# A change to a kernel

A Trainium2 kernel in raw Bass. Each change is traced through the code before it is run; then its result is given, and at the end why.

## The inputs

From the reference program:

~~~python
kernel_name = 'mk_sandwich_d1_jaxref_r8_e04fa8'
_drawn_inputs = setup_inputs
def setup_inputs(seed: int=0):
    np.random.seed(seed)
    _w = jnp.asarray
    def _L0_attn_setup():
        import jax, jax.numpy as jnp
        import numpy as np
        DIM = 256
        HIDDEN = 256
        HEADS = 4
        HD = HIDDEN // HEADS
        EPS = 1e-06
        BATCH = 4
        SEQ = 256
        key = jax.random.key(seed)
        k0, k1, k2, k3 = jax.random.split(key, 4)
        s = 0.02
        x = jax.random.normal(k0, (BATCH, SEQ, DIM), dtype=jnp.float32)
        W_in = jax.random.normal(k1, (HIDDEN, DIM), dtype=jnp.float32) * s
        W_gate = jax.random.normal(k2, (4 * HIDDEN, HIDDEN), dtype=jnp.float32) * s
        b_gate = jnp.zeros((4 * HIDDEN,), dtype=jnp.float32)
        rms_w = jnp.ones((HD,), dtype=jnp.float32)
        W_out = jax.random.normal(k3, (DIM, HIDDEN), dtype=jnp.float32) * s
        return {'x': x, 'W_in': W_in, 'W_gate': W_gate, 'b_gate': b_gate, 'rms_w': rms_w, 'W_out': W_out}
    _L0_attn_in = _L0_attn_setup()
    def _L0_ffn_setup():
        import jax, jax.numpy as jnp
        import numpy as np
        ALPHA = 1.702
        LIMIT = 7.0
        TOP_K = 4
        B, S, H = (1, 128, 256)
        E, D = (16, 256)
        key = jax.random.key(seed)
        ks = jax.random.split(key, 7)
        s = 0.02
        return {'hidden_states': jax.random.normal(ks[0], (B, S, H), dtype=jnp.float32), 'router_weight': jax.random.normal(ks[1], (E, H), dtype=jnp.float32) * s, 'router_bias': jax.random.normal(ks[2], (E,), dtype=jnp.float32) * s, 'gate_up_proj': jax.random.normal(ks[3], (E, H, 2 * D), dtype=jnp.float32) * s, 'gate_up_proj_bias': jax.random.normal(ks[4], (E, 2 * D), dtype=jnp.float32) * s, 'down_proj': jax.random.normal(ks[5], (E, D, H), dtype=jnp.float32) * s, 'down_proj_bias': jax.random.normal(ks[6], (E, H), dtype=jnp.float32) * s}
    _L0_ffn_in = _L0_ffn_setup()
    _d = {'L0_attn_x': _L0_attn_in['x'], 'L0_attn_W_in': _L0_attn_in['W_in'], 'L0_attn_W_gate': _L0_attn_in['W_gate'], 'L0_attn_b_gate': _L0_attn_in['b_gate'], 'L0_attn_rms_w': _L0_attn_in['rms_w'], 'L0_attn_W_out': _L0_attn_in['W_out'], 'L0_ffn_router_weight': _L0_ffn_in['router_weight'], 'L0_ffn_router_bias': _L0_ffn_in['router_bias'], 'L0_ffn_gate_up_proj': _L0_ffn_in['gate_up_proj'], 'L0_ffn_gate_up_proj_bias': _L0_ffn_in['gate_up_proj_bias'], 'L0_ffn_down_proj': _L0_ffn_in['down_proj'], 'L0_ffn_down_proj_bias': _L0_ffn_in['down_proj_bias']}
    _x0 = _d['L0_attn_x']
    _d['L0_attn_x'] = jax.random.normal(jax.random.fold_in(jax.random.key(seed), 1), (16, 256, 256), dtype=_x0.dtype)
    del _x0
    return _d
def setup_inputs(seed=0):
    import zlib
    import numpy as np
    out = dict(_drawn_inputs(seed))
    spreads = {'L0_attn_b_gate': (0.0, 0.1), 'L0_attn_rms_w': (1.0, 0.2)}
    factors = {}
    for name, (base, spread) in spreads.items():
        noise = np.random.default_rng([zlib.crc32(name.encode()), seed]).standard_normal(out[name].shape)
        drawn = base * np.exp(spread * noise) if base else spread * noise
        out[name] = jnp.asarray(drawn.astype(out[name].dtype))
    for name, factor in factors.items():
        out[name] = (out[name] * factor).astype(out[name].dtype)
    return out
~~~

## The kernel

This version passes the check below. Parts that the changes do not touch are left out, as marked.

~~~python
import concourse.bass as bass
from concourse import mybir
from contextlib import ExitStack
import math
import numpy as np
P = 128
BATCH, SEQ, DIM = 16, 256, 256
TOKENS = BATCH * SEQ
HEADS, HD = 4, 64
PAIRS = 2
KT = DIM // P
BLK = 512
BT = BLK // P
NBLK = TOKENS // BLK
# ... lines 15 to 17 left out
E, TOPK, FF = 16, 4, 256
# ... lines 19 to 21 left out
ZROWS = TOKENS * TOPK
TILES = (ZROWS + E * (P - 1)) // P
UN = 8
YU = 12
ARENA = 15136
MU = 16
NB = 3
NX = 3
A_LAG, D_LAG = 3, 4
HELD = 12
EARLY = 48
PADS_AT = 24
EARLY_AT = 4
# ... lines 35 to 41 stand in the diff
LN_EPS, RMS_EPS = 1e-5, 1e-6
MAGIC = float(0x5F1FFFF9)
ROOT_A, ROOT_B = 0.375 * 0.703952253, 0.375 * 0.703952253 * 2.38924456
SUMS = 2
PART = 1024
PARTS_GU, PARTS_DN = E * KT * 2 * FF // PART, E * KT * DIM // PART
PARTS = PARTS_GU + PARTS_DN
GU0 = PARTS_DN + 1
SLOTS = PARTS + 2
# ... lines 51 to 57 stand in the diff
X_BITS, A_BITS = 11, 9
C_IDENT, C_HALF, C_IOTA, C_BASE, C_DEST, C_SEL = 0, 128, 130, 146, 162, 178
C_PAD = C_SEL + 8 * P
C_SPARE = C_PAD + 2 * E
C_LEN = C_SPARE + 2 * SPARE
DUMP0 = TOKENS
B_TRI, B_ONE = 0, 128
B_LEN = 256
def constants():
    c = np.zeros((P, C_LEN), np.float32)
    p = np.arange(P)
    c[:, C_IDENT:C_IDENT + P] = np.eye(P)
    c[:, C_HALF:C_HALF + 2] = (p[:, None] // HD) == np.arange(2)
# ... lines 71 to 99 left out
def build(nc, x, w_in, w_gate, b_gate, rms_w, w_out, w_router, b_router, w_gu, b_gu, w_dn, b_dn,
# ... lines 101 to 108 left out
    with ctx:
# ... lines 110 to 133 left out
        PS = ctx.enter_context(nc.psum_tensor("PS", [P, 8, 512], f32))
# ... lines 135 to 140 left out
        def cut(n, parts=P):
            lo = at[0]
            at[0] += n
            assert at[0] <= ARENA
# ... lines 145 to 156 left out
        x2T = yn_flat.rearrange("p (k t) -> p k t", k=KT)
        WoT = cut(PAIRS * DIM).rearrange("p (k g) -> p k g", k=PAIRS)
        WrT = cut(KT * E).rearrange("p (k g) -> p k g", k=KT)
# ... lines 160 to 180 left out
        sT = [W[0:E, (SUMS * NBLK * PART + g * BLK):(SUMS * NBLK * PART + (g + 1) * BLK)] for g in range(NBLK)]
        z, z2 = [[W[:, n * PART:(n + 1) * PART].rearrange("p (u d) -> p u d", u=BT) for n in range(a * NBLK, (a + 1) * NBLK)]
                 for a in range(SUMS)]
        sat = [0]
        def tiny(n, dt=f32, parts=P):
            lo = sat[0]
            sat[0] += n
            assert sat[0] <= 1024
            v = small[0:parts, lo:lo + n]
            return v if dt == f32 else v.bitcast(dt)
        bG = tiny(CHUNKS)
        rmsw = tiny(1)
        r_sub = tiny(E)
        mv1 = tiny(NTILE * 2).rearrange("p (j s) -> p j s", s=2)
        r1 = tiny(NTILE)
        nv, na, nb_, ny = tiny(NTILE), tiny(NTILE), tiny(NTILE), tiny(NTILE)
        st2 = tiny(BT * 6).rearrange("p (j s) -> p j s", s=6)
        mv2 = tiny(BT * 2).rearrange("p (j s) -> p j s", s=2)
        mv3 = tiny(BT * 2).rearrange("p (j s) -> p j s", s=2)
        mr1 = tiny(NTILE)
        rs = tiny(BT + BT * HEADS + BT)
        r2, mr2, mr3 = tiny(BT), tiny(BT), tiny(BT)
# ... lines 203 to 209 stand in the diff
        st4 = tiny(2 * BT * 6).rearrange("p (j s) -> p j s", s=6)
        mv4 = tiny(2 * BT * 2).rearrange("p (j s) -> p j s", s=2)
        r4, mr4 = [[tiny(2 * BT) for _ in range(2)] for _ in range(2)]
        slot = [tiny(BT * TOPK, i32) for _ in range(2)]
        cnt_i = tiny(E, i32)
        ends, rise = tiny(E), tiny(E)
        taken = tiny(E + 1)
        from_row, row_sum = tiny(1), tiny(1)
        cols = tiny(2)
        ssq = tiny(PARTS)
        peak, peak_all, expo = tiny(1), tiny(1), tiny(1, i32)
        w_scale = [tiny(1), tiny(1)]
        gu_one, gu_inv, act_scale, y_inv = tiny(1), tiny(1), tiny(1), tiny(1)
# ... lines 223 to 229 left out
        before = sb("before", [P, E], bf16)
# ... lines 231 to 238 left out
        blk_in = [sem(f"blk_in{b}") for b in range(NBLK)]
# ... lines 240 to 252 left out
        x2_ready, x2T_mm, x2T_ready = sem("x2_ready"), sem("x2T_mm"), sem("x2T_ready")
        log_mm, wdiff, wexp_ready = sem("log_mm"), sem("wdiff"), sem("wexp_ready")
        chosen_ready, rank_mm, before_ready = sem("chosen_ready"), sem("rank_mm"), sem("before_ready")
        slot_ready = sem("slot_ready")
        rows_sent = [sem(f"rows_sent{b}") for b in range(2)]
        v_link = sem("v_link")
# ... lines 259 to 268 left out
        z2_in = [sem(f"z2_in{n}") for n in range(NBLK)]
# ... lines 270 to 276 left out
        def steps(step):
            for s in range(NBLK + 2):
                step(s)
# ... lines 280 to 285 left out
        def held(table, top, eng, first, n):
            _, values = nc.values_load_multi_w_load_instructions(
                table[0:1, ds(first, n)], engines=[eng], min_val=0, max_val=top,
# ... lines 289 to 294 left out
        def tiles(step, eng=None, name=None):
            known = []
            for j in range(TILES + D_LAG):
# ... lines 298 to 302 left out
                if name:
                    step(j, known[j] if j < TILES else None, known[j - D_LAG] if j >= D_LAG else None)
                else:
                    step(j)
# ... lines 307 to 312 left out
        def on(s0, lag):
            return 0 <= s0 - lag < NBLK
        @block.sync
        def _(sp):
# ... lines 317 to 327 left out
            sp.dma_start(WrT[:, 0, :], w_router[:, 0, :]).then_inc(s_w, 16)
            sp.dma_start(WrT[0:P - 1, 1, :], w_router[0:P - 1, 1, :]).then_inc(s_w, 16)
            sp.dma_start(WrT[P - 1:P, 1, :], b_router[P - 1:P, :]).then_inc(s_w, 16)
# ... lines 331 to 334 left out
            sp.dma_start(r_sub, w_router[P - 1:P, KT - 1, :].to_broadcast([P, E])).then_inc(s_w, 16)
# ... lines 336 to 361 left out
            for b in range(XRING + 1, NBLK):
                ring_x(b)
            sp.wait_ge(zero_ready, 1)
            for a in range(SUMS):
                sp.dma_start(sums[a][0:TOKENS, :].rearrange("(n p) d -> p n d", p=P),
                             zero[:, :].unsqueeze(1).to_broadcast([P, NTILE, DIM])).then_inc(zero_sent, 16)
            spare = routed[PAD0:PAD0 + SPARE * P, :].rearrange("(k p) d -> p k d", p=P)
            sp.dma_start(spare[:, :, 0:ROW - 2], K[:, C_PAD - DIM:C_SPARE - 2].unsqueeze(1).to_broadcast([P, SPARE, ROW - 2])).then_inc(pad_sent, 16)
            sp.dma_start(spare[:, :, ROW - 2:ROW], K[:, C_SPARE:C_LEN].rearrange("p (k d) -> p k d", d=2)).then_inc(pad_sent, 16)
            for t in range(NBLK - XRING, NBLK):
# ... lines 372 to 377 left out
            sp.wait_ge(gate_mm, NBLK * CHUNKS)
            rows_at, pairs_at = [], []
            for j in range(TILES):
                h, at, left = part(j)
                if at == 0:
# ... lines 383 to 385 left out
                    for lane in range(2):
                        sp.wait_ge(rows_sent[lane], 16 * (BT * TOPK // 2) * (NBLK if h else EARLY_AT + 1))
                if len(rows_at) == j:
                    top = PAD0 + (SPARE - 1) * P
                    rows_at += held(tab_row[h], top, mybir.EngineType.SP, at, min(HELD, left))
                    pairs_at += held(tab_m[h], top * (ROW // 2) + DIM // 2 + E - 1, mybir.EngineType.SP, at, min(HELD, left))
# ... lines 392 to 402 left out
            for g in range(NBLK):
                sp.dma_start(z[g], sums[0][BLK * g:BLK * (g + 1), :].rearrange("(u p) d -> p u d", p=P)).then_inc(blk_in[g], 16)
                sp.dma_start(z2[g], sums[1][BLK * g:BLK * (g + 1), :].rearrange("(u p) d -> p u d", p=P)).then_inc(z2_in[g], 16)
            sp.wait_ge(out_sent, 16 * NBLK)
        @block.tensor
        def _(pe):
            mm = nc.tensor.matmul
            pe.wait_ge(s_gate, 16 * 2)
            for n in range(2):
                for m in range(KT):
                    for k in range(KT):
                        last = mm(PS[:, 2 * n + m, :], WiT[:, k, m * P:(m + 1) * P],
                                  WgT[:, k, n * 512:(n + 1) * 512], start=(k == 0), stop=(k == KT - 1))
                    last.then_inc(wc_mm, 1)
            def keep_busy(count, bank):
                for _ in range(count):
                    mm(PS[:, bank, 0:B_LEN], triB, KB[:, :], start=True, stop=True)
            def transposes_x(t):
                pe.wait_ge(xn_ready, t + 1)
                for k in range(KT):
                    for j in range(BT):
                        last = nc.tensor.transpose(PS[:, k, j * P:(j + 1) * P], xn[:, j, k * P:(k + 1) * P], ident)
                    last.then_inc(xT_mm, 1)
            def gates(t, c):
                if t or c >= 2:
                    pe.wait_ge(gate_act, 8 * t + (c - 1))
                for k in range(KT):
                    if c == 0:
                        pe.wait_ge(xT_ready, 2 * t + (k + 1))
                    last = mm(PS[:, 2 + c % 2, :], WcT[:, k, c * P:(c + 1) * P], xT[:, k, :],
# ... lines 433 to 440 stand in the diff
                        last = mm(PS[:, 6, HEADS * j + 2 * q:HEADS * j + 2 * q + 2], csq[:, q, j * P:(j + 1) * P],
                                  K[:, C_HALF:C_HALF + 2], start=True, stop=True)
                last.then_inc(ms_mm, 1)
            def rms_transpose(t):
                pe.wait_ge(rms_ready, t + 1)
                nc.tensor.transpose(PS[0:BT * HEADS, 6, P:2 * P], rs[:, BT:BT + BT * HEADS], ident).then_inc(rT_mm, 1)
# ... lines 447 to 454 stand in the diff
                        lo = C_SEL + (j * PAIRS + q) * P
                        last = mm(PS[:, 4 + q, j * P:(j + 1) * P], K[0:BT * HEADS, lo:lo + P], rT,
                                  start=True, stop=True)
                last.then_inc(rb_mm, 1)
            def out_product(t):
                pe.wait_ge(h_ready, t + 1)
                for j in range(BT):
                    for q in range(PAIRS):
                        last = mm(PS[:, 4 + j // 2, (j % 2) * DIM:(j % 2 + 1) * DIM], hT[:, q, j * P:(j + 1) * P],
                                  WoT[:, q, :], start=(q == 0), stop=(q == PAIRS - 1))
                last.then_inc(y_mm, 1)
            def transposes_x2(t):
                pe.wait_ge(x2_ready, t + 1)
                for k in range(KT):
                    for j in range(BT):
# ... lines 470 to 484 stand in the diff
                pe.wait_ge(chosen_ready, t + 1)
                pe.wait_ge(before_ready, t + 1)
                R = PS[:, 7, 256:256 + BT * E].rearrange("p (j e) -> p j e", e=E)
                if t == EARLY_AT:
                    mm(PS[:, 7, 448:448 + E], oneB, before[:, :], start=True, stop=False)
                    mm(PS[:, 7, 448:448 + E], oneB, chosen[:, 0, :], start=False, stop=False)
                    for j in range(1, BT):
                        mm(PS[:, 7, 448:448 + E], oneB, chosen[:, j, :], start=False, stop=(j == BT - 1))
                mm(R, triB, chosen[:, :, :], start=True, stop=False)
                mm(R, oneB, before[:, :].unsqueeze(1).to_broadcast([P, BT, E]), start=False, stop=False)
                for j in range(BT - 1):
                    last = mm(R[:, j + 1:BT, :], oneB,
                              chosen[:, j:j + 1, :].to_broadcast([P, BT - 1 - j, E]),
                              start=False, stop=(j == BT - 2))
                last.then_inc(rank_mm, 1)
            def peaks(n):
                pe.wait_ge(peak_ready, n + 1)
                nc.tensor.transpose(PS[:, 7, 320:320 + P], spread, ident).then_inc(peak_mm, 1)
            def table_rows(h):
                pe.wait_ge(cols_ready, h + 1)
                n = LATE if h else EARLY
                for i in range(2):
                    last = mm(PS[0:1, 2, P + i * P:P + i * P + n], cols[:, i:i + 1], K[:, C_IDENT:C_IDENT + n],
                              start=True, stop=True)
                last.then_inc(tab_mm, 1)
            def step(s):
                new, mid, old = on(s, 0), on(s, 1), on(s, 2)
                for c in range(CHUNKS):
                    if (s, c) == (NBLK, 2):
# ... lines 514 to 539 stand in the diff
            transposes_x(0)
            pe.wait_ge(kb_ready, 1)
            steps(step)
            pe.wait_ge(low_done, PARTS)
            def row_transposes(j):
                pe.wait_ge(x_in[j % UN], 16 * (j // UN + 1))
                if j >= 1:
                    pe.wait_ge(xq_ready, j)
                for k in range(2 * KT):
                    last = nc.tensor.transpose(xT16[:, k * P:(k + 1) * P], xrow[j % UN][:, k * P:(k + 1) * P], ident16[:, :])
                last.then_inc(x_mm, 1)
            def gate_up(j, e):
                acc = PS[:, acc_bank(j), :]
# ... lines 553 to 556 left out
                for k in range(KT):
                    hi, lo = [w[:, h * PART + k * 2 * FF:h * PART + (k + 1) * 2 * FF] for h in range(2)]
                    mm(acc, xq[j % NX][:, k, :], hi, start=(k == 0), stop=False)
                    mm(acc, xq[j % NX][:, k, :], lo, start=False, stop=False)
                    last = mm(acc, xq[j % NX][:, KT + k, :], hi, start=False, stop=(k == KT - 1))
# ... lines 562 to 568 left out
            def down(j, e):
# ... lines 570 to 574 left out
                for k in range(KT):
                    hi, lo = [w[:, h * PART // 2 + k * DIM:h * PART // 2 + (k + 1) * DIM] for h in range(2)]
                    mm(acc, ah[j % 2][:, k, :], hi, start=(k == 0), stop=False)
                    mm(acc, ah[j % 2][:, k, :], lo, start=False, stop=False)
                    last = mm(acc, al[j % 2][:, k, :], hi, start=False, stop=(k == KT - 1))
                last.then_inc(y2_mm, 1)
            def tile_step(j, new, old):
# ... lines 582 to 585 left out
                if j >= D_LAG:
                    down(j - D_LAG, old)
                if j < TILES:
                    gate_up(j, new)
                if j == COUNT_AT:
                    pe.wait_ge(before_ready, NBLK + 1)
                    mm(PS[:, 2, 0:E], oneB, before[:, :], start=True, stop=True).then_inc(cnt_mm, 1)
# ... lines 593 to 603 left out
            def biases(g):
# ... lines 605 to 607 left out
                for u in range(BT):
                    last = mm(PS[:, 2 * (g % 3) + u // 2, (u % 2) * DIM:(u % 2 + 1) * DIM],
# ... lines 610 to 615 left out
            for g in range(NBLK):
                biases(g)
                if g + 2 < NBLK:
                    transpose_weights(g + 2)
        @block.scalar
        def _(act):
# ... lines 622 to 652 left out
            def norm_x1(t):
                act.wait_ge(r3_ready, t + 1)
                if t:
                    act.wait_ge(lo_ready, t)
                for j in range(BT):
                    last = nc.scalar.activation(x2[:, j, 0:DIM - 1], block_x(t)[:, j, 0:DIM - 1],
                                                ACT.Identity, bias=mr3[:, j:j + 1], scale=rs[:, j:j + 1])
                last.then_inc(x2_ready, 1)
            def row_high(t):
                if t < 2:
                    act.wait_ge((bias_out, nrow_out)[t], 16)
                act.wait_ge(x2_ready, t + 1)
                if t >= 2:
                    for lane in range(2):
                        act.wait_ge(rows_sent[lane], 16 * (BT * TOPK // 2) * (t - 1))
                copy(rows16[t % 2][:, :, 0:DIM], x2, scale=float(2 ** X_BITS)).then_inc(hi_ready, 1)
            def square(t):
                act.wait_ge(cell_ready, t + 1)
                if t:
                    act.wait_ge(y_mm, t)
                nc.scalar.activation(csq, cell, ACT.Square).then_inc(csq_ready, 1)
            def rms_row(t):
                act.wait_ge(rT_mm, t + 1)
                copy(rT, PS[0:BT * HEADS, 6, P:2 * P]).then_inc(rT_ready, 1)
            def tanh_c(t):
                act.wait_ge(cn_ready, t + 1)
                nc.scalar.activation(cn, cn, ACT.Tanh, scale=rmsw).then_inc(tanh_ready, 1)
            def norm_y(t):
                act.wait_ge(r2_ready, t + 1)
                if t:
                    act.wait_ge(log_mm, t)
                for j in range(BT):
                    last = nc.scalar.activation(yn[:, j, :], PS[:, 4 + j // 2, (j % 2) * DIM:(j % 2 + 1) * DIM],
                                                ACT.Identity, bias=mr2[:, j:j + 1], scale=r2[:, j:j + 1])
                last.then_inc(yn_ready, 1)
            def evac_x2(t):
                for k in range(KT):
                    act.wait_ge(x2T_mm, 2 * t + (k + 1))
                    copy(x2T[:, k, :], PS[:, k, :]).then_inc(x2T_ready, 1)
            def weights_exp(t):
                act.wait_ge(wdiff, t + 1)
                nc.scalar.activation(wexp, wexp, ACT.Exp).then_inc(wexp_ready, 1)
# ... lines 695 to 714 left out
            def weight_work(s, c):
                for n, at in enumerate(SQUARE_AT):
                    if at == (s, c):
                        squares(n)
                for n, at in enumerate(CONV_DN + CONV_GU):
                    if at == (s, c):
                        high(n)
            def step(s):
                new, mid, old = on(s, 0), on(s, 1), on(s, 2)
                for c in range(CHUNKS):
                    if c == 4 and old:
                        evac_x2(s - 2)
                    if c == 4 and mid:
                        tanh_c(s - 1)
                    if c == 0 and mid:
                        square(s - 1)
# ... lines 731 to 733 left out
                    if new:
                        gate_chunk(s, c)
                    if c == CHUNKS - 1 and mid:
                        norm_y(s - 1)
                    if c == CHUNKS - 1 and old:
                        row_high(s - 2)
                    if c == 1 and on(s, -1):
                        act.wait_ge(r1_ready, (1, 2, 3, 3, 3, 4, 5, 6)[s + 1])
                        norm_x(s + 1)
                    if c == 3 and mid:
                        rms_row(s - 1)
                    if c == 3 and old:
                        norm_x1(s - 2)
# ... lines 747 to 757 stand in the diff
                    act.wait_ge(gu_mm, j + 1 - NX)
                copy(xq[j % NX].rearrange("p k t -> p (k t)"), xT16).then_inc(xq_ready, 1)
            def tile_step(j):
                if j + 1 < TILES:
                    evac_row(j + 1)
                if 0 <= j - A_LAG < TILES:
                    t = j - A_LAG
                    act.wait_ge(aT_mm, t + 1)
                    copy(ah[t % 2], PS[:, 4 + t % 2, 0:FF].rearrange("p (k t) -> p k t", k=KT),
                         scale=act_scale).then_inc(ah_ready, 1)
                if j >= D_LAG:
                    t = j - D_LAG
                    u = t % YU
# ... lines 771 to 792 left out
            for g in range(NBLK):
                norm_z(g)
                if g + 4 < NBLK:
                    evac_weights(g + 4)
        @block.gpsimd
        def _(pool):
# ... lines 799 to 802 left out
            def scatter(t):
                b = t % 2
                per = BT * TOPK // 2
                pool.wait_ge(slot_ready, t + 1)
# ... lines 807 to 815 left out
            for e in range(E):
# ... lines 817 to 819 left out
                pool.dma_start(W[:, (GU0 + 1 + e) * PART:(GU0 + 2 + e) * PART].rearrange("p (k x) -> p k x", k=KT),
                               neg_mem[e:e + 1, :].unsqueeze(1).to_broadcast([P, KT, 2 * FF]),
                               accum_op=ALU.add).then_inc(minus_done, 16)
            for t in range(NBLK - 1):
                scatter(t)
            def last_row(jk):
                t = NBLK - 1
                if jk == 0:
                    pool.wait_ge(slot_ready, t + 1)
# ... lines 829 to 844 left out
            pool.wait_ge(x1_sent, 16 * NBLK)
            for g in range(NBLK):
# ... lines 847 to 849 left out
        def _(dve):
# ... lines 851 to 882 left out
            v.tensor_tensor(WrT[:, 0, :], WrT[:, 0, :], r_sub, ALU.subtract).then_inc(wr_ready, 1)
            v.tensor_tensor(WrT[0:P - 1, 1, :], WrT[0:P - 1, 1, :], r_sub[0:P - 1, :], ALU.subtract).then_inc(wr_ready, 1)
# ... lines 885 to 897 left out
            def scan(t):
                dve.wait_ge(gate_act, 8 * t + 4)
                L(v.tensor_tensor(g_i, g_i, g_c, ALU.mult))
                dve.sem_inc(u_ready, 1)
                dve.wait_ge(f_ready, t + 1)
                for q in range(PAIRS):
                    for b in range(BLK // SEQ):
                        w = slice(b * SEQ, (b + 1) * SEQ)
                        last = v.tensor_tensor_scan(cell[:, q, w], g_f[:, q, w], g_i[:, q, w], 0.0,
                                                    ALU.mult, ALU.add)
                last.then_inc(cell_ready, 1)
# ... lines 909 to 917 left out
            def residual(t):
                dve.wait_ge(yn_ready, t + 1)
                L(v.tensor_tensor(block_x(t), block_x(t), yn, ALU.add))
                stats(lambda j: block_x(t)[:, j, :], mv3, LN_EPS)
            def block_norms(t, mid, old, ahead):
                if not old:
                    L(v.memset(nv[:, 0:BT], 1.0))
                if ahead:
                    L(v.tensor_scalar(nv[:, BT + BT * HEADS:2 * BT + BT * HEADS], mv1[:, BT * ahead:BT * (ahead + 1), 1],
                                      LN_EPS, None, ALU.add))
                if mid:
                    dve.wait_ge(ms_mm, t + 1)
                    L(v.tensor_scalar(nv[:, BT:BT + BT * HEADS], PS[:, 6, 0:BT * HEADS], 1.0 / HD, RMS_EPS,
                                      ALU.mult, ALU.add))
                    def done(ins):
                        ins.then_inc(rms_ready, 1)
                        dve.wait_ge(rms_ready, t + 1)
                    w = BT + BT * HEADS + (BT if ahead else 0)
                    newton(w, rs[:, 0:w], done)
                else:
                    newton(BT, rs[:, 0:BT])
                if old:
                    v.scalar_tensor_tensor(mr3, mv3[:, :, 0], -1.0, rs[:, 0:BT], ALU.mult, ALU.mult).then_inc(r3_ready, 1)
                if ahead:
                    n = slice(BT * ahead, BT * (ahead + 1))
                    L(v.tensor_copy(r1[:, n], rs[:, BT + BT * HEADS:2 * BT + BT * HEADS]))
                    v.scalar_tensor_tensor(mr1[:, n], mv1[:, n, 0], -1.0, r1[:, n], ALU.mult, ALU.mult).then_inc(r1_ready, 1)
            def y_stats(t):
                dve.wait_ge(y_mm, t + 1)
                stats(lambda j: PS[:, 4 + j // 2, (j % 2) * DIM:(j % 2 + 1) * DIM], mv2, 4 * LN_EPS)
            def y_norm(done=r2_ready):
                a, b, y, x = na[:, 0:BT], nb_[:, 0:BT], ny[:, 0:BT], nv[:, 0:BT]
                L(v.tensor_scalar(y.bitcast(i32), x.bitcast(i32), -0.5, MAGIC, ALU.mult, ALU.add))
                L(v.tensor_tensor(a, y, y, ALU.mult))
                L(v.scalar_tensor_tensor(b, a, -ROOT_A, x, ALU.mult, ALU.mult))
                L(v.scalar_tensor_tensor(y, b, ROOT_B, y, ALU.add, ALU.mult))
                L(v.tensor_tensor(a, y, y, ALU.mult))
                L(v.scalar_tensor_tensor(b, a, 64.0 / 9, x, ALU.mult, ALU.mult))
                L(v.scalar_tensor_tensor(a, b, -10.0 / 3, b, ALU.add, ALU.mult))
                L(v.scalar_tensor_tensor(r2, a, 5.0, y, ALU.add, ALU.mult))
                v.scalar_tensor_tensor(mr2, mv2[:, :, 0], -1.0, r2, ALU.mult, ALU.mult).then_inc(done, 1)
            def scale_cell(t):
                dve.wait_ge(rb_mm, t + 1)
                v.tensor_tensor(cn, cell, PS[:, 4:6, :], ALU.mult).then_inc(cn_ready, 1)
            def hidden(t):
                dve.wait_ge(tanh_ready, t + 1)
                v.scalar_tensor_tensor(hT, g_o[t % 2], 1.0, cn, ALU.add, ALU.mult).then_inc(h_ready, 1)
            JK = [P, BT, TOPK, E]
# ... lines 966 to 977 stand in the diff
                    v.tensor_reduce(chosen[:, :, :], oh[:, :, :, :].rearrange("p j k e -> p j e k"), AX,
                                    ALU.add).then_inc(chosen_ready, 1)
            def row_low(t):
                dve.wait_ge(hi_ready, t + 1)
                v.scalar_tensor_tensor(rows16[t % 2][:, :, DIM:2 * DIM], x2, float(2 ** X_BITS),
                                       rows16[t % 2][:, :, 0:DIM], ALU.mult, ALU.subtract).then_inc(lo_ready, 1)
            def row_tails(t):
                Wb = Wd[:, ds(BT * t, BT), :]
                tails = rows[t % 2][:, :, DIM:ROW].rearrange("p j (e two) -> p j e two", two=2)
                v.tensor_scalar(tails[:, :, :, 0].bitcast(i32), dest.unsqueeze(2).to_broadcast([P, BT, E]),
                                float(BLK * t), None, ALU.add)
                dve.wait_ge(wexp_ready, t + 1)
                dve.wait_ge(chosen_ready, t + 1)
                L(v.tensor_tensor(wexp, wexp, chosen[:, :, :], ALU.mult))
                L(v.tensor_reduce(wsum, wexp, AX, ALU.add))
                L(v.reciprocal(wsum, wsum))
                L(v.tensor_tensor(Wb, wexp, wsum.unsqueeze(2).to_broadcast([P, BT, E]), ALU.mult))
                L(v.tensor_scalar(tails[:, :, :, 1], Wb, 0.5, None, ALU.mult))
            def slots(t):
                dve.wait_ge(rank_mm, t + 1)
                L(v.tensor_tensor(slot_e[:, :, :], PS[:, 7, 256:256 + BT * E].rearrange("p (j e) -> p j e", e=E),
                                  K[:, C_BASE:C_BASE + E].unsqueeze(1).to_broadcast([P, BT, E]), ALU.add))
                if t == EARLY_AT:
                    L(v.tensor_copy(cnt_i, PS[:, 7, 448:448 + E]))
                L(v.tensor_tensor(prod[:, :, :, :], oh[:, :, :, :],
                                  slot_e[:, :, :].unsqueeze(2).to_broadcast(JK), ALU.mult))
                with nc.allow_low_precision("one term of a sum is not zero, and it is an integer"):
                    v.tensor_reduce(slot[t % 2].rearrange("p (j k) -> p j k", k=TOPK), prod[:, :, :, :], AX,
                                    ALU.add).then_inc(slot_ready, 1)
                L(v.tensor_reduce(mstep[:, :], chosen[:, :, :].rearrange("p j e -> p e j"), AX, ALU.add))
                v.tensor_tensor(before[:, :], before[:, :], mstep[:, :], ALU.add).then_inc(before_ready, 1)
            def peak_row(which):
                lo, hi = ((0, PARTS_GU), (PARTS_GU, PARTS))[which]
                dve.wait_ge(squared, 1 + (PARTS_DN if which else PARTS))
                L(v.tensor_reduce(peak, ssq[:, lo:hi], AX, ALU.max))
                v.tensor_copy(spread, peak.to_broadcast([P, P])).then_inc(peak_ready, 1)
# ... lines 1014 to 1037 left out
            lows = [0]
            def low():
                n = lows[0]
                lows[0] += 1
                dve.wait_ge(high_done, n + 1)
                hi, lo = halves(order(n))
                e = 2 if order(n) >= PARTS_GU else 1
                v.scalar_tensor_tensor(lo, source(order(n)).rearrange("p (e x) -> p e x", e=e), w_scale[e - 1],
                                       hi, ALU.mult, ALU.subtract).then_inc(low_done, 1)
            def table_cols(h):
# ... lines 1048 to 1050 left out
                if h:
                    L(v.tensor_tensor(full, full, taken[:, 0:E], ALU.subtract))
# ... lines 1053 to 1067 left out
            def left_over():
# ... lines 1069 to 1071 left out
                L(v.tensor_tensor(taken[:, 1:E], ends[:, 1:E], ends[:, 0:E - 1], ALU.subtract))
                L(v.tensor_tensor(rise, taken[:, 1:E + 1], taken[:, 0:E], ALU.subtract))
# ... lines 1074 to 1076 left out
            def table_ints(h):
                n = LATE if h else EARLY
                row_at, e_at = [PS[0:1, 2, P + i * P:P + i * P + n] for i in range(2)]
                dve.wait_ge(tab_mm, h + 1)
                v.tensor_copy(tab_e[h][:, :], e_at)
                L(v.tensor_scalar(e_base[:, 0:n], e_at, float(DIM // 2), None, ALU.add))
                v.tensor_copy(tab_row[h][:, :], row_at)
                v.scalar_tensor_tensor(tab_m[h][:, :], row_at, float(ROW // 2), e_base[:, 0:n], ALU.mult,
                                       ALU.add).then_inc(tab_ready, 1)
            def step(s):
                mid, old = on(s, 1), on(s, 2)
                if mid:
                    scan(s - 1)
                if s == 1:
                    peak_row(1)
                if s == 4:
                    scales(0)
                if old:
# ... lines 1095 to 1101 stand in the diff
                    dve.wait_ge(blk_in[ahead], 16)
                    stats_x(ahead)
                if mid or old:
                    block_norms(s - 1, mid, old, ahead)
                if s == 1:
# ... lines 1107 to 1147 stand in the diff
                                       act_scale, ah[j % 2], ALU.mult, ALU.subtract).then_inc(al_ready, 1)
            def tile_step(j):
                if 0 <= j - A_LAG < TILES:
                    a_low(j - A_LAG)
                if j < TILES:
                    b = j % NB
                    acc = PS[:, acc_bank(j), :]
                    dve.wait_ge(sg_ready, j + 1)
                    L.send(v.tensor_scalar(up[j % 2], acc[:, FF:2 * FF], gu_hi, gu_lo, ALU.min, ALU.max))
                    L(v.scalar_tensor_tensor(glu[j % 2], sg[b], 1.0, acc[:, 0:FF], ALU.add, ALU.mult))
                    v.scalar_tensor_tensor(act_[b], glu[j % 2], glu_hi, up[j % 2], ALU.min, ALU.mult).then_inc(act_ready, 1)
                if j == COUNT_AT:
                    dve.wait_ge(cnt_mm, 1)
# ... lines 1161 to 1163 left out
                if j == COUNT_AT + 3:
                    table_ints(1)
# ... lines 1166 to 1190 left out
            for p in range(NBLK // 2):
# ... lines 1192 to 1227 left out
~~~

## The check

Each version is built for the chip and then run in the instruction-level simulator with its race detector on. The run must end, and the outputs must be finite and agree with the reference within bounds. A version can fail by a data race, a semaphore race, a deadlock, NaN or inf, wrong values, a read of memory that it has not written, or a refusal by the build. The simulator fills memory that was never written with NaN and refuses most reads of bytes that still belong to an earlier tile.

## Change 1, to the kernel above

~~~diff
--- before.py
+++ after.py
@@ -35,7 +35,6 @@
 COUNT_AT = 8
 LATE = TILES - EARLY
 SPARE = TILES - ZROWS // P
-STEADY = 4
 LIMIT, ALPHA = 7.0, 1.702
 GLU_TOP = LIMIT * (1.0 + math.tanh(LIMIT * ALPHA / 2))
 EXP_LOW = 40
@@ -51,7 +50,7 @@
 XRING = 5
 CONV_DN = ((1, 4), (1, 6), (2, 2), (2, 4), (2, 6), (3, 2), (3, 4), (3, 6))
 CONV_GU = ((4, 4), (4, 6), (5, 2), (5, 4), (5, 6), (6, 2), (6, 4), (6, 6), (7, 2), (7, 4), (7, 6),
-           (8, 0), (8, 2), (8, 4), (8, 5), (8, 6))
+           (8, 0), (8, 1), (8, 2), (8, 3), (9, 0))
 SQUARE_AT = (((0, 4),) * 2 + ((0, 5),) * 2 + ((0, 6),) * 2 + ((0, 7),) * 2
              + ((1, 2), (1, 3), (1, 3), (1, 5), (1, 5), (1, 7), (1, 7))
              + ((2, 0),) + ((2, 4),) * 3 + ((2, 5),) + ((3, 0),) + ((3, 4),) * 3)
@@ -203,7 +202,7 @@
         rT = tiny(P, parts=BT * HEADS)
         top = tiny(BT * 8).rearrange("p (j s) -> p j s", s=8)
         topi = tiny(BT * 8, u32).rearrange("p (j s) -> p j s", s=8)
-        logit = PS[:, 7, 0:BT * E].rearrange("p (j s) -> p j s", s=E)
+        logit = [PS[:, 7 if t < NBLK - 1 else 3, 0:BT * E].rearrange("p (j s) -> p j s", s=E) for t in range(NBLK)]
         wexp = tiny(BT * E).rearrange("p (j s) -> p j s", s=E)
         wsum = tiny(BT)
         dest = K[:, C_DEST:C_DEST + BT]
@@ -433,8 +432,7 @@
                               start=(k == 0), stop=(k == KT - 1))
                 last.then_inc(gate_mm, 1)
             def mean_square(t):
-                if not STEADY <= t + 1 < NBLK:
-                    keep_busy(8, 6)
+                keep_busy(8, 6)
                 pe.wait_ge(csq_ready, t + 1)
                 for j in range(BT):
                     for q in range(PAIRS):
@@ -447,8 +445,7 @@
             def rms_spread(t):
                 if t:
                     pe.wait_ge(yn_ready, t)
-                if not STEADY <= t + 1 < NBLK:
-                    keep_busy(6, 4)
+                keep_busy(6, 4)
                 pe.wait_ge(rT_ready, t + 1)
                 for q in range(PAIRS):
                     for j in range(BT):
@@ -470,15 +467,15 @@
                         last = nc.tensor.transpose(PS[:, k, j * P:(j + 1) * P], x2[:, j, k * P:(k + 1) * P], ident)
                     last.then_inc(x2T_mm, 1)
             def logits(t):
-                if t:
+                if 0 < t < NBLK - 1:
                     pe.wait_ge(slot_ready, t)
-                else:
+                if t == 0:
                     pe.wait_ge(wr_ready, 2)
                     pe.wait_ge(scale_ready, 1)
                 pe.wait_ge(x2T_ready, 2 * t + 2)
                 for j in range(BT):
                     for k in range(KT):
-                        last = mm(PS[:, 7, E * j:E * (j + 1)], x2T[:, k, j * P:(j + 1) * P], WrT[:, k, :],
+                        last = mm(logit[t][:, j, :], x2T[:, k, j * P:(j + 1) * P], WrT[:, k, :],
                                   start=(k == 0), stop=(k == KT - 1))
                 last.then_inc(log_mm, 1)
             def ranks(t):
@@ -514,26 +511,41 @@
                         table_rows(0)
                     if c == CHUNKS - 1 and on(s, -1):
                         transposes_x(s + 1)
-                    if 0 < s < STEADY and c == 0:
+                    if s and new and c == 0:
                         keep_busy(6, 6)
                     if new:
                         gates(s, c)
+                    if (s, c) == (NBLK, 1):
+                        keep_busy(24, 6)
                     if c == 1 and mid:
                         mean_square(s - 1)
                     if (s, c) in ((1, 2), (4, 0)):
                         peaks(s // 4)
+                    if (s, c) == (NBLK, 3):
+                        keep_busy(10, 3)
                     if c == 3 and mid:
                         rms_transpose(s - 1)
                     if c == 3 and mid:
                         rms_spread(s - 1)
                     if c == 3 and old:
                         transposes_x2(s - 2)
-                    if c == 4 and old:
-                        logits(s - 2)
-                    if c == 4 and mid:
-                        out_product(s - 1)
-                    if c == 6 and old:
-                        ranks(s - 2)
+                    if s < NBLK:
+                        if c == 4 and old:
+                            logits(s - 2)
+                        if c == 4 and mid:
+                            out_product(s - 1)
+                        if c == 6 and old:
+                            ranks(s - 2)
+                if s == NBLK:
+                    keep_busy(10, 3)
+                    out_product(NBLK - 1)
+                    logits(NBLK - 2)
+                    keep_busy(40, 3)
+                if s == NBLK + 1:
+                    ranks(NBLK - 2)
+                    keep_busy(6, 3)
+                    logits(NBLK - 1)
+                    ranks(NBLK - 1)
             pe.wait_ge(s_const, 32)
             pe.wait_ge(s_w, 16 * 8)
             pe.wait_ge(wc_copy, 4)
@@ -747,11 +759,34 @@
                     if c == 5 and old:
                         weights_exp(s - 2)
                     weight_work(s, c)
+            def next_to_last():
+                s = NBLK
+                square(s - 1)
+                rms_row(s - 1)
+                norm_x1(s - 2)
+                weight_work(s, 0)
+                tanh_c(s - 1)
+                evac_x2(s - 2)
+                for c in range(1, 4):
+                    weight_work(s, c)
+                row_high(s - 2)
+                norm_y(s - 1)
+            def last():
+                s = NBLK + 1
+                norm_x1(s - 2)
+                weights_exp(s - 3)
+                evac_x2(s - 2)
+                weight_work(s, 0)
+                weights_exp(s - 2)
+                row_high(s - 2)
             act.wait_ge(r1_ready, 1)
             norm_x(0)
             evac_x(0)
             act.wait_ge(half_b, 1)
-            steps(step)
+            for s in range(NBLK):
+                step(s)
+            next_to_last()
+            last()
             def evac_row(j):
                 act.wait_ge(x_mm, j + 1)
                 if j >= NX:
@@ -966,12 +1001,12 @@
             def choose(t):
                 dve.wait_ge(log_mm, t + 1)
                 for j in range(BT):
-                    last = v.max(top[:, j, :], logit[:, j, :])
+                    last = v.max(top[:, j, :], logit[t][:, j, :])
                 L(last, True)
                 for j in range(BT):
-                    last = v.max_index(topi[:, j, :], top[:, j, :], logit[:, j, :])
+                    last = v.max_index(topi[:, j, :], top[:, j, :], logit[t][:, j, :])
                 L(last)
-                v.tensor_tensor(wexp, logit, top[:, :, 0:1].to_broadcast([P, BT, E]), ALU.subtract).then_inc(wdiff, 1)
+                v.tensor_tensor(wexp, logit[t], top[:, :, 0:1].to_broadcast([P, BT, E]), ALU.subtract).then_inc(wdiff, 1)
                 L(v.tensor_tensor(oh[:, :, :, :], K[:, C_IOTA:C_IOTA + E].unsqueeze(1).unsqueeze(1).to_broadcast(JK),
                                   topi[:, :, 0:TOPK].unsqueeze(3).to_broadcast(JK), ALU.is_equal))
                 with nc.allow_low_precision("counts up to four are exact in bfloat16"):
@@ -1095,7 +1130,7 @@
                     residual(s - 2)
                 if on(s, 3):
                     row_low(s - 3)
-                if s in (2, 3, 4, 5, 6, 7, 8):
+                if s in (2, 3, 4, 5, 6, 7):
                     low()
                 ahead = s + 2 if XRING <= s + 2 < NBLK else 0
                 if ahead:
@@ -1107,41 +1142,61 @@
                     scales(1)
                 if on(s, 3):
                     row_tails(s - 3)
-                if s in (2, 3, 5, 6, 7, 8):
+                if s in (2, 3, 5, 6, 7):
                     low()
-                if s == 8:
-                    low()
-                if s == NBLK + 1:
-                    slots(s - 3)
                 if mid:
                     scale_cell(s - 1)
                     if on(s, 3):
                         slots(s - 3)
                     hidden(s - 1)
-                if s == 8:
-                    low()
-                if s == NBLK:
-                    table_ints(0)
                 if old:
                     choose(s - 2)
-                if s in (1, 2, 3, 4, 5, 6, 7, 8):
+                if s >= 1:
                     low()
                 if mid:
                     y_stats(s - 1)
                     y_norm()
                 if s == 3:
                     peak_row(0)
-                if s == 8:
-                    low()
                 if s == EARLY_AT + 3:
                     table_cols(0)
                     left_over()
-                if s == NBLK + 1:
-                    row_low(s - 2)
-                    row_tails(s - 2)
-                    slots(s - 2)
-                    assert lows[0] == PARTS
-            steps(step)
+            def next_to_last():
+                s = NBLK
+                scan(s - 1)
+                residual(s - 2)
+                row_low(s - 3)
+                block_norms(s - 1, True, True, 0)
+                row_tails(s - 3)
+                low()
+                slots(s - 3)
+                scale_cell(s - 1)
+                low()
+                hidden(s - 1)
+                table_ints(0)
+                low()
+                low()
+                y_stats(s - 1)
+                y_norm()
+                row_low(s - 2)
+            def last():
+                s = NBLK + 1
+                residual(s - 2)
+                block_norms(s - 1, False, True, 0)
+                choose(s - 3)
+                low()
+                row_tails(s - 3)
+                slots(s - 3)
+                low()
+                choose(s - 2)
+                row_low(s - 2)
+                row_tails(s - 2)
+                slots(s - 2)
+                assert lows[0] == PARTS
+            for s in range(NBLK):
+                step(s)
+            next_to_last()
+            last()
             def a_low(j):
                 dve.wait_ge(ah_ready, j + 1)
                 v.scalar_tensor_tensor(al[j % 2], PS[:, 4 + j % 2, 0:FF].rearrange("p (k t) -> p k t", k=KT),
~~~

### Trace

**Step 1. The hunks.**
- `STEADY` is removed.
- `CONV_GU`: the last four positions become (8,1), (8,2), (8,3), (9,0).
- `logit` becomes a list: bank 7 for t = 0..6, bank 3 for t = 7.
- `mean_square` and `rms_spread`: `keep_busy(8, 6)` and `keep_busy(6, 4)` become unconditional.
- `logits`: no `slot_ready` wait for t = 7; the output is `logit[t]`.
- PE `step`: `keep_busy(6, 6)` at c = 0 for s = 1..7; `keep_busy(24, 6)` at (8,1); several `keep_busy(·, 3)`; new tail order for s = 8 and 9.
- ACT: `next_to_last` and `last` replace steps 8 and 9.
- DVE `choose` reads `logit[t]`.
- DVE: `low()` calls move; `next_to_last` and `last` replace steps 8 and 9.

NBLK = 4096/512 = 8 and PARTS = 16 + 8 = 24.

**Step 2. Counts.** `low()` runs 6 times (s = 2..7), 5 times (s = 2, 3, 5, 6, 7), 7 times (s = 1..7), 4 times in `next_to_last` and twice in `last`. The sum is 24, so the assert holds. ACT reaches (8,0)..(8,3) and (9,0), giving 24 highs, 19 of them before s = 8. DVE issues 18 lows before s = 8. Its four in step 8 need `high_done` 19..22, and its last two need 23 and 24. ACT lines 747 to 753 of `step` are partly left out.

**Step 3. A wait cycle in step 8?**
- PE order: `table_rows(0)` at (8,2) lies after `keep_busy(24,6)` and `mean_square(7)`; then `rms_transpose(7)`, `rms_spread(7)`, `transposes_x2(6)`, `out_product(7)`, `logits(6)`.
- `scan(7)` feeds `square(7)`, `mean_square(7)`, `block_norms`, then `rms_row(7)` and `norm_x1(6)`.
- The first DVE low needs high 19, issued at (7,6). `slots(5)` needs `ranks(5)` from PE step 7.
- `scale_cell(7)` needs `rms_spread(7)`. The next low needs high 20, which ACT issues before `tanh_c(7)`.
- - The two lows after `hidden(7)` need highs 21 and 22, behind `evac_x2(6)`, which needs `transposes_x2(6)`, whose own wait is for `norm_x1(6)`.
- `norm_y(7)` waits for `r2_ready` 8 and `log_mm` 7. `logits(6)` needs `slot_ready` 6 and `x2T_ready` 14, both earlier. `row_high(6)` needs the scatters of blocks up to 4.

Every wait has an earlier producer. The waits inside `high` are left out.

**Step 4. A wait cycle in step 9?** `residual(7)` follows `norm_y(7)`, and `block_norms` gives `r3_ready` 8. `norm_x1(7)` also needs `lo_ready` 7, from `row_low(6)` at the end of `next_to_last`. `choose(6)` gives `wdiff` 7 for `weights_exp(6)`. PE runs `transposes_x2(7)`, then `ranks(6)` on `chosen_ready` 7 and `before_ready` 7. The low after `choose(6)` needs high 23, from step 8. The next low needs high 24, after `evac_x2(7)`, whose own wait is for PE's transposes. `choose(7)` needs `logits(7)`, which needs `x2T_ready` 16. No cycle forms.

**Step 5. Bank 3.** `keep_busy(10, 3)` at (8,3) follows `mean_square(7)`, which waits for `csq_ready` 8; `square(7)` follows all gate chunks of block 7 on ACT, via `cell_ready` and queue order. `gate_chunk` itself is left out. `table_rows` and `table_ints` use bank 2. The last filler on bank 3 precedes `logits(7)` on PE, and the Trainium skill ("TensorE: Matmul & The Clock Gate") states that matmuls start and end in program order. `choose(7)` reads after `log_mm` 8, and no filler follows. Each logit group opens with `start=(k == 0)`.

**Step 6. Bank 7 in the tail.** `logits(6)` writes after `slot_ready` 6, when the read of R in `slots(5)` is done (`L` link). `ranks(6)` waits for `chosen_ready` 7, raised by the last instruction of `choose(6)`, behind `L` links. `ranks(7)` waits for `chosen_ready` 8, raised after `slots(6)`. `logits(7)` avoids bank 7 while `slots(6)` reads it, so the dropped wait has nothing left to protect.

**Step 7. Bank 6 fillers.** `keep_busy` writes `PS[:, 6, 0:256]`. Readers are `block_norms` (columns 0:16) and `rms_row` (128:256, after `rT_mm`). `rms_spread(t)` waits for `rT_ready` t+1, and `rms_transpose(t)` waits for `rms_ready` t+1, both at c = 3 of step t+1. The fillers at c = 0 and c = 1 of step t+2 come after both waits on the PE queue. For (8,1): `rT_ready` 7 was awaited in step 7. Both readers are finished.

**Step 8. Bank 4 filler.** `keep_busy(6, 4)` follows `pe.wait_ge(yn_ready, t)`, so `norm_y(t-1)` has read banks 4 and 5. `y_stats(t-1)` precedes it through `r2_ready`. This covers t = 3..6, the new cases.

**Step 9. `x2T` aliases `yn`.** `x2T = yn_flat.rearrange(...)`. `evac_x2(6)` writes after `norm_x1(6)`, which follows `residual(6)` through `r3_ready`. `norm_y(7)` waits for `log_mm` 7, so `logits(6)` has read `x2T`. `evac_x2(7)` follows `residual(7)` the same way. `x2` is rewritten by `norm_x1(7)` after `lo_ready` 7; `transposes_x2(6)` is covered by the waits in `evac_x2(6)`.

**Step 10. `wexp`, `chosen`, `oh` and `before`.** `choose(6)` writes `wexp` after `row_tails(5)`, and `choose(7)` after `row_tails(6)`, whose reads are linked by `L`. `choose(7)` rewrites `chosen` after `slots(6)`, which waits for `rank_mm` 7 and links the `mstep` reduce. `before` is updated after `rank_mm`. `oh` is read by an `L`-linked product.

**Step 11. `rows` and `slot` against the scatter.** `row_tails(6)` writes the tails of `rows[0]` and `slots(6)` writes `slot[0]`; scatter(4) reads both. `row_high(6)` waits for `rows_sent` 16·8·5 per lane, and `row_low(6)` waits for `hi_ready` 7 before both writes. For block 7, `row_high(7)` waits for 16·8·6 (scatter 5), and `row_low(7)` precedes `row_tails(7)`. For block 5, `row_low(5)` precedes as well.

**Step 12. Exactness of the `rows_sent` wait.** Scatters of several blocks share each lane semaphore. The Trainium skill ("DMA: Bandwidth & Descriptors") warns that a later DMA's early increments can fill a count. The wait in `row_high(t)` for blocks 0..t-2 is exact if scatter(t-1) has not begun.
- Old order: `row_high(t)` ran at c = 7 of step t+2, after `slots(t-1)` in that same DVE step, so `slot_ready` alone never held scatter(t-1) back. Whatever makes the wait exact lies in lines 807 to 815, which are left out.
- `row_high(6)`: `slots(5)` again precedes it, with threshold 640 unchanged. `row_high(7)`: `slots(6)` precedes it, threshold 768.
- If scatter(t-1) waits on `hi_ready` t+1 there, `row_high(7)` depends on `weights_exp(7)`, hence `choose(7)`, none of which waits on scatter(6) in the printed lines.

The printed lines show no fault and cannot settle this place.

**Step 13. `nv`, `rs` and `mr3`.** `block_norms(8, False, True, 0)` writes `rs[:, 0:4]` and `mr3` after `residual(7)`, which waits for `norm_y(7)`, issued after `norm_x1(6)` read them. `yn_ready` 8 comes from a later instruction on a queue that the Trainium skill ("PSUM — Partial Sum Buffer") calls strict FIFO. `r2` is rewritten in `y_norm` after `residual(6)` awaited `norm_y(6)`.

**Step 14. Forecast.** Counts agree, no cycle appears, and each moved access has a wait. The riskiest new access is `logits(7)` in bank 3 without `slot_ready`; it is closed by `pe.wait_ge(csq_ready, t + 1)` for the gate reads and by matmul order for the fillers. The remaining risk sits in the unprinted `high` and `scatter`. A pass is expected.

Verdict before the run: it passes the check (chance of passing: 66 in 100).

### Result

The version passed the check. It also gave the right result on a Trainium2 chip.

## Why change 1 passed

A near version failed with a data race:

~~~text
PsumBankConflict: PSUM bank conflict (core 0): PE WRITE(PS) and the earlier DVE READ(PS) both use PSUM bank 7, partitions 0-31, and nothing orders them: the earlier instruction is DVE instruction #231 and engine PE is only synchronized with DVE instructions through #220.
Prior Instruction I-18764 : DVE TensorTensor wait:S[rank_mm]>=1 out=[dt.float32@slot_e_set:[[64, 128], [1, 64]]] in=[dt.float32@PS_set+3840:[[4096, 128], [1, 64]], dt.float32@K_set+146:[[1264, 128], [0, 4], [1, 16]]] op=AluOpType.add  update:S[v_link]++1
[cut]
~~~

From that version to this one:

~~~diff
--- before.py
+++ after.py
@@ -203,5 +203,5 @@
         top = tiny(BT * 8).rearrange("p (j s) -> p j s", s=8)
         topi = tiny(BT * 8, u32).rearrange("p (j s) -> p j s", s=8)
-        logit = PS[:, 7, 0:BT * E].rearrange("p (j s) -> p j s", s=E)
+        logit = [PS[:, 7 if t < NBLK - 1 else 3, 0:BT * E].rearrange("p (j s) -> p j s", s=E) for t in range(NBLK)]
         wexp = tiny(BT * E).rearrange("p (j s) -> p j s", s=E)
         wsum = tiny(BT)
@@ -468,7 +468,7 @@
                     last.then_inc(x2T_mm, 1)
             def logits(t):
-                if t:
-                    pe.wait_ge(chosen_ready, t)
-                else:
+                if 0 < t < NBLK - 1:
+                    pe.wait_ge(slot_ready, t)
+                if t == 0:
                     pe.wait_ge(wr_ready, 2)
                     pe.wait_ge(scale_ready, 1)
@@ -476,5 +476,5 @@
                 for j in range(BT):
                     for k in range(KT):
-                        last = mm(PS[:, 7, E * j:E * (j + 1)], x2T[:, k, j * P:(j + 1) * P], WrT[:, k, :],
+                        last = mm(logit[t][:, j, :], x2T[:, k, j * P:(j + 1) * P], WrT[:, k, :],
                                   start=(k == 0), stop=(k == KT - 1))
                 last.then_inc(log_mm, 1)
@@ -1002,10 +1002,10 @@
                 dve.wait_ge(log_mm, t + 1)
                 for j in range(BT):
-                    last = v.max(top[:, j, :], logit[:, j, :])
+                    last = v.max(top[:, j, :], logit[t][:, j, :])
                 L(last, True)
                 for j in range(BT):
-                    last = v.max_index(topi[:, j, :], top[:, j, :], logit[:, j, :])
+                    last = v.max_index(topi[:, j, :], top[:, j, :], logit[t][:, j, :])
                 L(last)
-                v.tensor_tensor(wexp, logit, top[:, :, 0:1].to_broadcast([P, BT, E]), ALU.subtract).then_inc(wdiff, 1)
+                v.tensor_tensor(wexp, logit[t], top[:, :, 0:1].to_broadcast([P, BT, E]), ALU.subtract).then_inc(wdiff, 1)
                 L(v.tensor_tensor(oh[:, :, :, :], K[:, C_IOTA:C_IOTA + E].unsqueeze(1).unsqueeze(1).to_broadcast(JK),
                                   topi[:, :, 0:TOPK].unsqueeze(3).to_broadcast(JK), ALU.is_equal))
~~~

The weak place is PSUM bank 7. `logits` writes its columns 0:64, and `slots` reads the ranks in columns 256:320. The deciding rule comes from the Trainium skill ("PSUM — Partial Sum Buffer"), and the message agrees with it: two engines must be ordered per bank and quadrant, even on disjoint columns.

In the near version `logits(t)` has `pe.wait_ge(chosen_ready, t)` in place of the `slot_ready` wait; its other wait, on `x2T_ready`, leads for `logits(1)` back only to DVE work that precedes `slots(0)`. `chosen_ready` 1 comes from `choose(0)` in step 2, but `slots(0)` reads bank 7 in step 3. I-18764 is that read: it waits on `rank_mm>=1`, writes `slot_e`, and reads `PS_set+3840`, which is 7·512 + 256. The PE write is not named. It is likely `logits(1)`, since `ranks(1)` waits for `chosen_ready` 2, which is raised after `slots(0)`. On a chip the skill gives status 1004 and wrong reads for such an overlap (not run).

In the passing version `pe.wait_ge(slot_ready, t)` holds `logits(t)`, t = 1..6, until `slots(t-1)` has made its `L`-linked read. For t = 7 the wait is dropped, and `7 if t < NBLK - 1 else 3` moves the write to bank 3, away from the read in `slots(6)`. Gate reads of bank 3 precede `csq_ready` 8 on ACT, and matmul order puts the fillers first.

The trace in hindsight. The forecast was right. Step 6 decided it, with the `slot_ready` 6 wait for `logits(6)` and the move to bank 3 for `logits(7)`; step 5 cleared bank 3.

Step 2 has one false line: "ACT lines 747 to 753 of `step` are partly left out". The diff prints 747 to 757 in full; the omitted ACT `step` lines are 731 to 733. Its counts hold: 6 + 5 + 7 + 4 + 2 = 24 lows, and 19 highs before s = 8.

Steps 3 (`high`), 5 (`gate_chunk`), 11 and 12 (`scatter`) rested on left-out lines, and the `hi_ready` wait in step 12 was a guess. The result shows no deadlock and no reported race on `rows_sent`; it does not show which line makes that wait exact.

To carry over. When a change weakens or drops a PE wait before a matmul into PSUM, list every other engine's read or write of that bank and quadrant, at any column, and check that a remaining wait is raised only once the last of them is complete or that the write has moved to a free bank.
